# A change to a kernel

A Trainium2 kernel in raw Bass. Each change is traced through the code before it is run; then its result is given, and at the end why.

## The inputs

The reference program's inputs, by name, type and shape:

~~~text
L0_attn_x: float32 [4, 512, 128]
L0_attn_Wq: float32 [128, 128]
L0_attn_bq: float32 [128]
L0_attn_Wk: float32 [128, 128]
L0_attn_bk: float32 [128]
L0_attn_Wv: float32 [128, 128]
L0_attn_bv: float32 [128]
L0_attn_Wo: float32 [128, 128]
L0_attn_bo: float32 [128]
L0_ffn_W_r: float32 [128, 128]
L0_ffn_W_k: float32 [128, 128]
L0_ffn_W_v: float32 [128, 128]
L0_ffn_mu_r: float32 [128]
L0_ffn_mu_k: float32 [128]
L0_c: float32 [4, 128]
L0_wmod: float32 [128, 768]
~~~

## The kernel

This version passes the check below. Parts that the changes do not touch are left out, as marked.

~~~python
import struct
from contextlib import ExitStack
import concourse.bass as bass
from concourse import mybir
F32 = mybir.dt.float32
BF16 = mybir.dt.bfloat16
ACT = mybir.ActivationFunctionType
ALU = mybir.AluOpType
AX = mybir.AxisListType
P = 128
EPS = 1e-5
GATE_FLOOR = 0.25
MASKED = -1e30
ONES = struct.unpack("<f", struct.pack("<I", 0x3F803F80))[0]
def adaln_block(nc, x, Wq, bq, Wk, bk, Wv, bv, Wo, bo, W_r, W_k, W_v, mu_r, mu_k, c, wmod, out):
    B, S, E = x.shape
    D = 8
    NT = S // P
    BLK = 64
    NB = S // BLK
    REACH = P // BLK
    WIN = 2 * REACH + 1
    PAIRS = E // D // 2
    GP = 4
    NG = PAIRS // GP
    NGROUPS = B * NG
    STEPS = NGROUPS * NB
    PARTS = 3
    PRODUCTS = [(0, 0), (0, 1), (0, 2), (1, 0), (1, 1), (2, 0)]
    MAX_ROW = len(PRODUCTS)
    VW = 32
    RING = 4
    LAG = 1
    UNITS = GP * NB // 2
    WARM = 20, 7, 5, 42
    WARM_BETWEEN = 2
    WARM_ROWS = 6
    OPENING = UNITS - 1
    CAUGHT_UP = [[(UNITS - 1, UNITS), (UNITS + 1,)], [(UNITS + 2,), (UNITS + 3,)], [(UNITS + 6,), (UNITS + 7,)]]
    BETWEEN = UNITS + 4, UNITS + 5
    EXTRA = 12, 13
    ORDER = {(False, False, False): (3, 2), (False, False, True): (1, 2), (False, True, False): (3, 1), (False, True, True): (2, 0),
             (True, False, False): (2, 2), (True, False, True): (1, 2), (True, True, False): (3, 1), (True, True, True): (1, 2)}
    assert E == P and S % P == 0 and NG * GP == PAIRS and GP * VW == P
    STATS, DEVIATION, NORMAL, NORMAL_END, TURN, Q, K, V, Q_END, K_END = range(10)
    PREPARE_AT = {2: [9, 11, 12, 13, 14, 15, 17, 19, 16, 18], 3: [15, 16, 19, 20, 22, 23, 25, 29, 24, 27]}
    (COLUMNS, SPREAD, SIZE, FLOOR, SPREAD_END, SIZE_END, FLOOR_END, BIAS, TURN_WEIGHTS, GATED, FOLD, FOLD_END) = range(12)
    GATES_AT = [2, 3, 4, 5, 6, 7, 8, 9, 9, 10, 28, 30]
    OUT_TURN, OUT, STATS2, DEVIATION2, NORMAL2, NORMAL2_END, TURN2, MIX_GATE, MIX_KEY, GATE, KEY, SQUARE, VALUE, SUM = range(14)
    FINISH_AT = {0: [20, 21, 22, 23, 24, 24, 27, 28, 31, 31, 33, 33, 35, 36],
                 1: [36, 38, 39, 40, 41, 41, 44, 45, 47, 48, 49, 49, 52, 53],
                 2: [51, 53, 54, 54, 55, 55, 57, 58, 58, 60, 61, 61, 63, 64]}
    MOVES_AT = {1: [(5, Q, 1), (6, K, 1), (7, Q_END, 1), (9, K_END, 1)],
                2: [(15, Q, 0), (17, Q_END, 0), (18, K, 0), (19, K_END, 0), (20, Q, 1), (21, Q_END, 1), (22, K, 1), (23, K_END, 1)],
                3: [(24, Q, 0), (26, Q_END, 0), (27, K, 0), (28, K_END, 0), (29, Q, 1), (30, Q_END, 1), (31, K, 1), (32, K_END, 1)]}
    COPIES_AT = {2: 10, 3: 11}
    ROWS_FROM = 3 * P
    HALF = NT // 2
    FINISHES = [(0, 0, NT), (1, 0, NT), (2, 0, NT), (3, 0, HALF), (3, HALF, NT)]
    HURRIED = B - 2
    TAIL = [(3, OUT_TURN), (3, OUT), (4, OUT_TURN), (3, STATS2), (3, DEVIATION2), (4, OUT), (4, STATS2), (4, DEVIATION2),
            (3, NORMAL2), (3, TURN2), (4, NORMAL2), (3, GATE), (4, TURN2), (3, KEY), (3, SQUARE), (4, GATE), (4, KEY),
            (4, SQUARE), (3, VALUE), (3, SUM), (4, VALUE), (4, SUM)]
    WARM_END = {(4, OUT): 14, (3, TURN2): 4}
    TILES_TO = [NT, 2 * NT, 3 * NT, 3 * NT + HALF, 4 * NT]
    ctx = ExitStack()
    with ctx:
        def sb(name, shape, dt=F32):
            return ctx.enter_context(nc.sbuf_tensor(name, shape, dt))
        def sem(name):
            return ctx.enter_context(nc.semaphore(name))
# ... lines 72 to 81 left out
        cols = sb("cols", [P, 7])
# ... lines 83 to 103 left out
        xn1 = sb("xn1", [P, NT, E])
# ... lines 105 to 109 left out
        k_ops = [sb(f"k_ops{b}", [P, PAIRS, S], BF16) for b in range(B)]
        vals = [sb(f"vals{b}", [P, NB, PAIRS, VW]) for b in range(B)]
        neg_max = sb("neg_max", [P, 2, 2, NB // 4, 2, GP])
        max_rest = sb("max_rest", [P, 2, NB // 4, 2, GP])
        max_parts = sb("max_parts", [P, 2, NB // 4, 2, PARTS, GP], BF16)
        max_rows = sb("max_rows", [2 * PARTS * GP * NB // 4, 2, P], BF16)
        probs = sb("probs", [P, RING, GP, WIN * BLK])
        sums_T = sb("sums_T", [P, 2, S])
        inv = sb("inv", [P, 2, NT, 2 * GP])
        o_tok = sb("o_tok", [P, NT, E])
        o_T = sb("o_T", [P, S])
        h2 = sb("h2", [P, 1 + S])
        h2_part = xn1[:, :, :].rearrange("p t e -> p (t e)")
        mixed = sb("mixed", [P, 2, S])
        gate_r = sb("gate_r", [P, NT, E])
        k_relu = sb("k_relu", [P, S])
        k_sq = sb("k_sq", [P, S])
        h2_diff = k_sq
        y2 = k_relu[:, :].rearrange("p (t e) -> p t e", t=NT)
        ps = ctx.enter_context(nc.psum_tensor("ps", [P, 4, 2, 512], F32))
        ps_sum = ps[:, 3, 1, :]
        x_in = [sem(f"x_in{b}") for b in range(B)]
        c_in, wmod_in, wmod_rest_in, qk_w_in, v_w_in, mix_in, small_in, bo_in, out_done = (sem(n) for n in (
            "c_in", "wmod_in", "wmod_rest_in", "qk_w_in", "v_w_in", "mix_in", "small_in", "bo_in", "out_done"))
        q_in = [[sem(f"q_in{b}_{g}") for g in range(NG)] for b in range(B)]
        k_in = [[sem(f"k_in{b}_{g}") for g in range(NG)] for b in range(B)]
        copied_in = [sem(f"copied_in{b}") for b in range(B)]
        max_in = [[sem(f"max_in{n}_{blk}") for blk in range(NB // 2)] for n in range(NGROUPS)]
        MIX, SMALL, COPIES = 4 * 16, 5 * 16, 4 * 16
        MOVES = len(PRODUCTS) * 16
        OUTS = len(FINISHES) * 16
        slot_full = [sem(f"slot_full{n}") for n in range(4)]
        PLACE = {}
        (pv_done, half_set, zeroed, identF_set, band_set, rstd_set, rstd2_set, q0_cleared, k0_cleared, vals_cleared,
         vals1_cleared, vals_set, identB_set, h2_zero, c_tanh, silu_set, siluT_set, modT_set, mod2_set, cols_set, turned_set, wqk_set,
         var_set, var2_set, xn_set, xn2_set, hT_set, hi_set, mid_set, lo_set, rest_set, v0_set, v1_set, g_set,
         gates_set, bo_set, wT_set, diff_set, part_set, mixed_set, gated_set, neg_max_set, parts_set, rows_out, probs_set, sums_out, o_set,
         biased, oT_set, x1_set, h2_set, r_set, relu_set, sq_set, y_set, x2_set, pool_steps, dve_steps) = (
            sem(n) for n in (
                "pv_done half_set zeroed identF_set band_set rstd_set rstd2_set q0_cleared k0_cleared vals_cleared "
                "vals1_cleared vals_set identB_set h2_zero c_tanh silu_set siluT_set modT_set mod2_set cols_set turned_set wqk_set "
                "var_set var2_set xn_set xn2_set hT_set hi_set mid_set lo_set rest_set v0_set v1_set g_set "
                "gates_set bo_set wT_set diff_set part_set mixed_set gated_set neg_max_set parts_set rows_out probs_set sums_out o_set "
                "biased oT_set x1_set h2_set r_set relu_set sq_set y_set x2_set pool_steps dve_steps").split())
        def read_out(what, a=0, b=0):
            if what == "exp" and turned_at(a, b):
                (n, h), = turned_at(a, b)
                return rows_out, 2 * n + h + 1
            return {"c": (siluT_set, 1), "mod": (modT_set, 2), "cols": (cols_set, 5), "mod2": (mod2_set, 2),
                    "gates": (g_set, 2 * a + 2), "mixes": (wT_set, 3),
                    "max": (neg_max_set, a + 1), "xnT": (hT_set, a + 1),
                    "qk": (rest_set, b + 1) if a == 0 else (hi_set, 4 * a + 2 * b),
                    "v": (v1_set, a + 1), "rows": (rows_out, 2 * a + b + 1), "exp": (probs_set, 2 * a + b + 1),
                    "sums": (o_set, a + 1 + (b > 0)), "o": (oT_set, a + 1), "wo": (x1_set, a + 1), "xn2T": (h2_set, a + 1),
                    "r": (r_set, a + 1), "k2": (relu_set, a + 1), "v2": (y_set, a + 1)}[what]
        def full(*key):
            slot, bank, count = PLACE[key]
            return slot_full[slot], count
        def bank_of(*key):
            slot, bank, count = PLACE[key]
            return ps[:, slot, bank, :]
        def slot_of(*key):
            return ps[:, PLACE[key][0], :, :]
        def window(i):
            lo, hi = max(i - REACH, 0), min(i + REACH + 1, NB)
            return lo, hi, BLK * (lo - i + REACH), BLK * (hi - i + REACH)
        def group(n):
            return divmod(n, NG)
        def max_units(s, half):
            if s < len(CAUGHT_UP):
                return list(CAUGHT_UP[s][half])
            first = UNITS + 4 + 2 * (s - 1) + half + sum(s > extra for extra in EXTRA)
            return [u for u in range(first, first + 1 + (half and s in EXTRA)) if u < NGROUPS * UNITS]
        def split_at(s):
            return [(n, h) for n in range(1, NGROUPS) for h in range(2) if s == NB * (n - 1) + 3 + 4 * h - ((n, h) > (2, 0))]
        def turned_at(s, half):
            return [] if half else split_at(s - 1)
        def opening_at(q):
            return {2: [TURN], 5: [V], 12: [Q]}.get(q, [])
        def preparing_at(s):
            return [(1, stage) for at, stage in enumerate((K, Q_END, K_END)) if s == at] + [(b, stage) for b, steps in PREPARE_AT.items() for stage, at in enumerate(steps) if s == at]
        def moving_at(s):
            return [(b, stage, g) for b, moves in MOVES_AT.items() for at, stage, g in moves if s == at]
        def gating_at(s):
            return [stage for stage, at in enumerate(GATES_AT) if s == at]
        def finishing_at(s):
            return [(f, stage) for f, steps in FINISH_AT.items() for stage, at in enumerate(steps) if s == at]
        def passing_at(s):
            return bool({stage for b, stage in preparing_at(s) if b > 1} & {TURN, Q, K, V} or normalised_at(s)
                        or set(gating_at(s)) & {COLUMNS, SPREAD, SPREAD_END, TURN_WEIGHTS}
                        or {stage for f, stage in finishing_at(s)} & {OUT_TURN, OUT, TURN2, GATE, KEY, VALUE})
        def order_at(s):
            if s % NB == LAG or not max_units(s, 1):
                return 3, 2
            return ORDER[tuple(passing_at(t) for t in (s - 1, s, s + 1))]
        def normalised_at(s):
            found = [(n, 0, NT) for n in range(NGROUPS - 1) if s == NB * (n + 1) + 2 + (n == NGROUPS - 2)]
            return found + [(NGROUPS - 1, 0, HALF)] * (s == STEPS - 1)
        def ended_at(s):
            n, i = divmod(s, NB)
            if n == NGROUPS - 1 and i == NB // 2 - 1 + REACH:
                return [(n, 0, HALF)]
            return [(n, HALF if n == NGROUPS - 1 else 0, NT)] * (i == NB - 1)
        FULL_HIGH = slice(1, WIN, WIN - 2), slice(0, 3, 2)
        LOW_HIGH = slice(0, WIN, WIN - 1), slice(1, 3)
        LOW_FULL = slice(0, WIN - 1, WIN - 2), slice(1, 4, 2)
        LOW, HIGH = (slice(0, 1), slice(1, 2)), (slice(WIN - 1, WIN), slice(2, 3))
        def edges(i):
            return HIGH if i < REACH else LOW if i >= NB - REACH else LOW_HIGH
        def words(t):
            return t.rearrange("p a s -> p (a s)").bitcast(F32)
        def first_norm(b):
            if b == 1:
                return mean_var1[:, :, :], rstd1[:, :], xn1[:, :, :]
            return mean_var[:, 0, :, :], rstd[:, 0, :], xn[:, 0, :, :]
        def pe_program():
            held, filled_to, units, spare = {}, [0] * 4, [1], [0]
            def place(key, slot, banks):
                for old in dict.fromkeys(held[slot, n] for n in banks if (slot, n) in held):
                    pe.wait_ge(*read_out(*old))
                for n in banks:
                    held[slot, n] = key
                filled_to[slot] += 1
                PLACE[key] = slot, banks[0], filled_to[slot]
                return slot_full[slot]
            def unit(*key):
                slot = units[0] % 3
                units[0] += 1
                return ps[:, slot, :, :], place(key, slot, (0, 1))
            def bank(*key, at=(3, 0), roomy=False):
                slot, n = divmod(spare[0] % 6, 2) if roomy else at
                spare[0] += roomy
                return ps[:, slot, n, :], place(key, slot, (n,))
            def keep_warm(times, to):
                for t in range(times):
                    pe.transpose(to[:, 0:P], identF[:, :], identF[:, :])
            def turn_first(b, at=(3, 0)):
                pe.wait_ge(xn_set, NT * (b + 1))
                to, filled = bank("xnT", b, at=at)
                for t in range(NT):
                    e = pe.transpose(to[:, t * P:(t + 1) * P], first_norm(b)[2][:, t, :], identF[:, :])
                e.then_inc(filled)
            def project(b, k, at=(3, 0)):
                if k == 0:
                    pe.wait_ge(hT_set, b + 1)
                    if b == 0:
                        pe.wait_ge(wqk_set, 2)
                to, filled = bank("qk", b, k, at=at)
                pe.matmul(to, wqk[:, k, :], hT[:, b % 2, :], start=True, stop=True).then_inc(filled)
            def project_v(b, at=(3, 0)):
                if b == 0:
                    pe.wait_ge(v_w_in, 16)
                to, filled = bank("v", b, at=at)
                for i in range(NB):
                    for m in range(2):
                        e = pe.matmul(to[BLK * m:BLK * (m + 1), BLK * i:BLK * (i + 1)], hT[:, b % 2, BLK * i:BLK * (i + 1)],
                                      w_in[:, 2, :].rearrange("c (p m d) -> c m p d", m=2, d=D)[:, m, :, :],
                                      start=True, stop=True)
                e.then_inc(filled)
            def prepare(b, stage):
                if stage == TURN:
                    turn_first(b)
                elif stage in (Q, K):
                    project(b, stage - Q, at=(3, 1) if (b, stage) == (1, K) else (3, 0))
                elif stage == V:
                    project_v(b)
            def masked_in_place(to, m, half, masks):
                where, kinds = masks
                wide = to[BLK * half:BLK * (half + 1), m, 0:WIN * BLK].rearrange("p (w s) -> p w s", w=WIN)
                half_rows = slice(BLK * m, BLK * (m + 1))
                pe.matmul(wide[:, where, :], identB[half_rows, half_rows], band[half_rows, kinds, :], start=True, stop=False,
                          skip_group_check=True)
# ... lines 282 to 310 left out
            def turn_maxima(n, h, to):
                pe.wait_ge(parts_set, 2 * n + h + 1)
                return pe.transpose(to[0:2 * PARTS * GP * NB // 4, 0:P // 2].bitcast(BF16),
                                    max_parts[:, h, :, :, :, :].rearrange("p i m c a -> p (i m c a)"), identB[:, :])
# ... lines 315 to 336 left out
            def weighted_sums(s):
                n, i = divmod(s, NB)
                b, g = group(n)
                lo, hi, c0, c1 = window(i)
                pe.wait_ge(probs_set, 2 * (s + 1))
                if i == 0:
                    if g == 0:
# ... lines 344 to 346 left out
                    if n:
                        pe.wait_ge(sums_out, n)
                if n == NGROUPS - 1 and i == NB // 2 + REACH:
                    pe.wait_ge(sums_out, NGROUPS)
                for pp in range(GP):
                    e = pe.matmul(ps_sum[VW * pp:VW * (pp + 1), BLK * lo:BLK * hi], vals[b][:, i, GP * g + pp, :],
# ... lines 353 to 355 left out
            def normalise(n, t0, t1):
                pe.wait_ge(sums_out, n + 1 + (t0 > 0))
                to, filled = bank("sums", n, t0, roomy=t0 > 0)
                for t in range(t0, t1):
                    e = pe.transpose(to[:, t * P:(t + 1) * P], sums_T[:, n % 2, t * P:(t + 1) * P], identF[:, :])
                e.then_inc(filled)
# ... lines 362 to 382 left out
            def finish(f, stage):
                b, t0, t1 = FINISHES[f]
                if stage == OUT_TURN:
                    pe.wait_ge(o_set, NG * b + NG + (t0 > 0))
                    to, filled = bank("o", f, roomy=b == B - 1)
                    for t in range(t0, t1):
                        e = pe.transpose(to[:, t * P:(t + 1) * P], o_tok[:, t, :], identF[:, :])
                    e.then_inc(filled)
                elif stage == OUT:
                    pe.wait_ge(oT_set, f + 1)
                    if f == 0:
                        pe.wait_ge(gated_set, 2)
                    to, filled = bank("wo", f, roomy=b == B - 1)
                    for t in range(t0, t1):
                        e = pe.matmul(to[:, t * P:(t + 1) * P], o_T[:, t * P:(t + 1) * P], wo_gated[:, b, :],
                                      start=True, stop=True)
                    e.then_inc(filled)
                elif stage == TURN2:
                    pe.wait_ge(xn2_set, TILES_TO[f])
                    to, filled = bank("xn2T", f, roomy=b == B - 1)
                    for t in range(t0, t1):
                        e = pe.transpose(to[:, t * P:(t + 1) * P], xn[:, 1, t, :], identF[:, :])
                    e.then_inc(filled)
                elif stage == GATE:
                    pe.wait_ge(h2_set, f + 1)
                    if f == 0:
                        pe.wait_ge(wT_set, 3)
                    if b < B - 1:
                        pe.wait_ge(mixed_set, 2 * f + 1)
                    else:
                        pe.wait_ge(wT_set, 7)
                    to, filled = bank("r", f, roomy=b == B - 1)
                    for t in range(t0, t1):
                        if b < B - 1:
                            e = pe.matmul(to[:, t * P:(t + 1) * P], mixed[:, 0, t * P:(t + 1) * P], wT[:, 5, :],
                                          start=True, stop=True)
                        for before in range(2 if b == B - 1 else 0):
                            e = pe.matmul(to[:, t * P:(t + 1) * P], h2[:, 1 - before + t * P:1 - before + (t + 1) * P],
                                          wT[:, before, :], start=before == 0, stop=before == 1, skip_group_check=True)
                    e.then_inc(filled)
                elif stage == KEY:
                    if b < B - 1:
                        pe.wait_ge(mixed_set, 2 * f + 2)
                    to, filled = bank("k2", f, roomy=b == B - 1)
                    if b < B - 1:
                        e = pe.matmul(to, wT[:, 6, :], mixed[:, 1, :], start=True, stop=True)
                    for before in range(2 if b == B - 1 else 0):
                        e = pe.matmul(to[:, P * t0:P * t1], wT[:, 2 + before, :], h2[:, 1 - before + P * t0:1 - before + P * t1],
                                      start=before == 0, stop=before == 1)
                    e.then_inc(filled)
                elif stage == VALUE:
                    pe.wait_ge(sq_set, f + 1)
                    to, filled = bank("v2", f, roomy=b == B - 1)
                    for t in range(t0, t1):
                        e = pe.matmul(to[:, t * P:(t + 1) * P], k_sq[:, t * P:(t + 1) * P], wv_gated[:, b, :],
                                      start=True, stop=True)
                    e.then_inc(filled)
# ... lines 440 to 462 left out
            def passing(s):
                for b, stage in preparing_at(s):
                    if b > 1:
                        prepare(b, stage)
                for stage in gating_at(s):
                    gate(stage)
                for f, stage in finishing_at(s):
                    finish(f, stage)
                for n, t0, t1 in normalised_at(s):
                    normalise(n, t0, t1)
            def first_rows(h):
                to, filled = bank("rows", 0, h)
                turn_maxima(0, h, to[:, ROWS_FROM:]).then_inc(filled)
# ... lines 476 to 507 left out
        def act_program():
            def modulated(b):
                if b == 0:
                    act.wait_ge(modT_set, 2)
                elif b >= 2:
                    act.wait_ge(*full("v", b - 2))
                act.wait_ge(*full("xnT", b))
                act.activation(hT[:, b % 2, :], bank_of("xnT", b), ACT.Identity, bias=modT[:, 0, b:b + 1],
                               scale=modT[:, 1, b:b + 1]).then_inc(hT_set)
# ... lines 517 to 532 left out
            def split_second(b, k):
                act.wait_ge(rest_set, 2 * b + k + 1)
                act.copy(qk_parts_of[b % 2][:, k, 1, :], qk_rest[:, k, :]).then_inc(mid_set)
            def values(b):
                act.wait_ge(vals_set, 2 * (b + 1))
                act.wait_ge(*full("v", b))
                act.copy(vals[b][0:BLK, :, :, 0:D],
                         bank_of("v", b)[0:BLK, :].rearrange("p (i h d) -> p i h d", i=NB, d=D)).then_inc(v0_set)
                if b < 2:
                    act.copy(vals[b][BLK:P, :, :, 16:16 + D],
                             bank_of("v", b)[BLK:P, :].rearrange("p (i h d) -> p i h d", i=NB, d=D)).then_inc(v1_set)
            def prepare(b, stage):
                if stage == TURN:
                    modulated(b)
                elif stage in (Q, K):
                    split_first(b, stage - Q)
                elif stage == V:
                    values(b)
                elif stage in (Q_END, K_END):
                    split_second(b, stage - Q_END)
            def move_maxima(n, h):
                if n:
                    for blk in (2 * h, 2 * h + 1):
                        act.wait_ge(max_in[n - 1][blk], 16)
                act.wait_ge(*full("rows", n, h))
                act.copy(max_rows[:, h, :], bank_of("rows", n, h)[0:2 * PARTS * GP * NB // 4, ROWS_FROM:ROWS_FROM + P // 2].bitcast(BF16)).then_inc(rows_out)
            def exp_scores(s, half):
                lo, hi, c0, c1 = window(s % NB)
                if s >= RING and half == 0:
                    act.wait_ge(pv_done, s - RING + 1)
                act.wait_ge(*full("exp", s, half))
                act.activation(probs[:, s % RING, half::2, c0:c1], slot_of("exp", s, half)[:, :, c0:c1], ACT.Exp).then_inc(probs_set)
            def sums(n, t0, t1, s):
                if n >= 2:
                    act.wait_ge(*full("sums", n - 2, 0))
                act.wait_ge(pv_done, s + 1)
                act.copy(sums_T[:, n % 2, P * t0:P * t1], ps_sum[:, P * t0:P * t1]).then_inc(sums_out)
            def gate(stage):
                if stage == TURN_WEIGHTS:
                    act.wait_ge(cols_set, 5)
                    act.wait_ge(*full("mixes"))
                    act.copy(wT[:, 4, :], bank_of("mixes")[:, 2 * E:3 * E]).then_inc(wT_set)
                    for k in range(2):
                        act.copy(wT[:, 5 + k, :], bank_of("mixes")[:, k * E:(k + 1) * E]).then_inc(wT_set)
                elif stage in (FOLD, FOLD_END):
                    k = (stage - FOLD) // (FOLD_END - FOLD)
                    act.wait_ge(wT_set, 3)
                    for before in range(2):
                        act.activation(wT[:, 2 * k + before, :], wT[:, 5 + k, :], ACT.Identity,
                                       scale=cols[:, 3 + k + 2 * before:4 + k + 2 * before]).then_inc(wT_set)
            def finish(f, stage):
                b, t0, t1 = FINISHES[f]
                ts, columns = slice(t0, t1), slice(P * t0, P * t1)
                before = min(f - 1, 2)
                if stage == OUT_TURN:
                    if f:
                        act.wait_ge(*full("wo", before))
                    act.wait_ge(*full("o", f))
                    act.activation(o_T[:, columns], bank_of("o", f)[:, columns], ACT.Identity, bias=cols[:, 2:3],
                                   scale=2.0).then_inc(oT_set)
                elif stage == TURN2:
                    if f == 0:
                        act.wait_ge(h2_zero, 1)
                        act.wait_ge(mod2_set, 2)
                    else:
                        act.wait_ge(mixed_set, 2 * min(f, B - 1))
                    act.wait_ge(*full("xn2T", f))
                    act.activation(h2[:, 1 + P * t0:1 + P * t1], bank_of("xn2T", f)[:, columns], ACT.Identity,
                                   bias=modT[:, 2, b:b + 1], scale=modT[:, 3, b:b + 1]).then_inc(h2_set)
                elif stage == GATE:
                    if f:
                        act.wait_ge(y_set, before + 1)
                    act.wait_ge(*full("r", f))
                    act.activation(gate_r[:, ts, :].rearrange("p t e -> p (t e)"), bank_of("r", f)[:, columns], ACT.Tanh,
                                   scale=0.5).then_inc(r_set)
                elif stage == KEY:
                    if f:
                        act.wait_ge(x2_set, before + 1)
                    act.wait_ge(*full("k2", f))
                    act.activation(k_relu[:, columns], bank_of("k2", f)[:, columns], ACT.Relu).then_inc(relu_set)
                elif stage == SQUARE:
                    if f:
                        act.wait_ge(*full("v2", before))
                    act.wait_ge(relu_set, f + 1)
                    act.square(k_sq[:, columns], k_relu[:, columns]).then_inc(sq_set)
# ... lines 618 to 665 left out
        def dve_program():
            steps = [0]
            def step(instruction):
                instruction.then_inc(dve_steps)
                steps[0] += 1
            def deviation(source, at, u, mv, made):
                for t, tile in zip(at, source):
                    step(dve.bn_stats(stats[:, u, t, :], xt[:, tile, :]))
                dve.wait_ge(dve_steps, steps[0])
                for t in at:
                    dve.bn_aggr(mv[:, t, :], stats[:, u, t, :]).then_inc(made)
            def first_deviation(b, t0, t1):
                if t0 == 0:
                    dve.wait_ge(x_in[b], 16)
                    if b >= 2:
                        dve.wait_ge(rstd_set, b)
                        dve.wait_ge(xn_set, NT * b)
                mv, rs, to = first_norm(b)
                deviation(range(NT * b + t0, NT * b + t1), range(t0, t1), 0, mv, var_set)
            def normal(tiles, at, mv, rs, to, made):
                for t, tile in zip(at, tiles):
                    dve.tensor_scalar(to[:, t, :], xt[:, tile, :], mv[:, t, 0:1], rs[:, t:t + 1],
                                      ALU.subtract, ALU.mult).then_inc(made)
            def first_normal(b):
                dve.wait_ge(rstd_set, b + 1)
                mv, rs, to = first_norm(b)
                normal(range(NT * b, NT * (b + 1)), range(NT), mv, rs, to, xn_set)
            def rest_of(k):
                dve.wait_ge(hi_set, k + 1)
                dve.scalar_tensor_tensor(qk_rest[:, k, :], bank_of("qk", 0, k), cols[:, k:k + 1],
                                         qk_parts_of[0][:, k, 0, :], ALU.add, ALU.subtract).then_inc(rest_set)
            def low_of(k):
                dve.wait_ge(mid_set, k + 1)
                dve.tensor_tensor(qk_parts_of[0][:, k, 2, :], qk_rest[:, k, :], qk_parts_of[0][:, k, 1, :],
                                  ALU.subtract).then_inc(lo_set)
            def values(b):
                dve.wait_ge(v0_set, b + 1)
                dve.tensor_copy(vals[b][BLK:P, :, :, 16:16 + D],
                                bank_of("v", b)[BLK:P, :].rearrange("p (i h d) -> p i h d", i=NB, d=D)).then_inc(v1_set)
            def prepare(b, stage):
                if stage in (STATS, DEVIATION):
                    first_deviation(b, HALF * (stage - STATS), HALF * (stage - STATS + 1))
            def maxima(q):
                n, u = divmod(q, UNITS)
                i2, pp = divmod(u, GP)
                i = 2 * i2
                w0 = REACH - i - 1 if i < REACH else 0
                w1 = NB - i + REACH - 1 if i + 1 >= NB - REACH else WIN - 1
                h, blk = divmod(i2, NB // 4)
                if n >= 2 and pp == 0 and blk == 0:
                    dve.wait_ge(parts_set, 2 * (n - 2) + h + 1)
                dve.wait_ge(*full("max", q))
                dve.tensor_reduce(neg_max[:, n % 2, h, blk, :, pp], slot_of("max", q)[:, :, BLK * w0:BLK * (w1 + 1)], AX.X,
                                  ALU.max, negate=True).then_inc(neg_max_set)
            def sums(n, t0, t1, s):
                dve.wait_ge(*full("sums", n - 2, 0))
                dve.wait_ge(pv_done, s + 1)
                dve.tensor_copy(sums_T[:, n % 2, P * t0:P * t1], ps_sum[:, P * t0:P * t1]).then_inc(sums_out)
            def normalise(n, t0, t1):
                b, g = group(n)
# ... lines 726 to 733 left out
                dve.tensor_tensor(dst, turned[:, :, :, 0:D],
                                  inv[:, n % 2, ts, :].unsqueeze(3).to_broadcast([P, nt, 2 * GP, D]), ALU.mult).then_inc(o_set)
            def gate(stage):
                if stage == COLUMNS:
                    dve.wait_ge(*full("mod2"))
                    made = bank_of("mod2")[:, 0:2 * B].rearrange("p (k b) -> p k b", k=2)
                    dve.tensor_copy(modT[:, 2:3, :], made[:, 0:1, :]).then_inc(mod2_set)
                    dve.tensor_scalar(modT[:, 3:4, :], made[:, 1:2, :], 1.0, None, ALU.add).then_inc(mod2_set)
                elif stage in (SPREAD, SPREAD_END):
                    k = (stage - SPREAD) // (SPREAD_END - SPREAD)
                    dve.wait_ge(*full("gates", k))
                    dve.tensor_scalar(g_sign[:, k, :], bank_of("gates", k), 0.0, 0.5, ALU.is_ge, ALU.subtract).then_inc(g_set)
                elif stage in (SIZE, SIZE_END):
                    k = (stage - SIZE) // (SIZE_END - SIZE)
                    dve.wait_ge(g_set, 2 * k + 1)
                    dve.scalar_tensor_tensor(g_size[:, k, :], g_sign[:, k, :], 2.0, bank_of("gates", k), ALU.mult, ALU.mult).then_inc(g_set)
                elif stage in (FLOOR, FLOOR_END):
                    k = (stage - FLOOR) // (FLOOR_END - FLOOR)
                    dve.wait_ge(g_set, 2 * k + 2)
                    dve.scalar_tensor_tensor(g_size[:, k, :], g_size[:, k, :], GATE_FLOOR, g_sign[:, k, :], ALU.max, ALU.mult).then_inc(gates_set)
            def finish(f, stage):
                b, t0, t1 = FINISHES[f]
                ts, columns = slice(t0, t1), slice(P * t0, P * t1)
                hurried, before = b >= HURRIED, min(f - 1, 2)
                xb = xt[:, NT * b + t0:NT * b + t1, :]
                if stage == OUT:
                    dve.wait_ge(biased, b + 1)
                    dve.wait_ge(*full("wo", f))
                    dve.tensor_tensor(xb, bank_of("wo", f)[:, columns].rearrange("p (t e) -> p t e", e=E), xb,
                                      ALU.add).then_inc(x1_set)
                elif stage == STATS2:
                    if f:
                        dve.wait_ge(rstd2_set, before + 1)
                        dve.wait_ge(xn2_set, TILES_TO[before])
                    dve.wait_ge(x1_set, f + 1)
                    end = t1 if hurried else HALF
                    deviation(range(NT * b + t0, NT * b + end), range(t0, end), 1, mean_var[:, 1, :, :], var2_set)
                elif stage == DEVIATION2 and not hurried:
                    deviation(range(NT * b + HALF, NT * b + t1), range(HALF, t1), 1, mean_var[:, 1, :, :], var2_set)
                elif stage == NORMAL2 and hurried:
                    dve.wait_ge(*full("xn2T", before))
                    dve.wait_ge(rstd2_set, f + 1)
                    normal(range(NT * b + t0, NT * b + t1), range(t0, t1), mean_var[:, 1, :, :], rstd[:, 1, :], xn[:, 1, :, :], xn2_set)
                elif stage == MIX_GATE and b == HURRIED:
                    dve.wait_ge(*full("v2", f - 1))
                    dve.wait_ge(h2_set, f + 1)
                    dve.tensor_tensor(h2_diff[:, :], h2[:, 0:S], h2[:, 1:1 + S], ALU.subtract).then_inc(diff_set)
                    dve.wait_ge(*full("k2", f - 1))
                    dve.wait_ge(diff_set, f + 1)
                    for k in range(2):
                        dve.scalar_tensor_tensor(mixed[:, k, :], h2_diff[:, :], cols[:, 5 + k:6 + k], h2[:, 1:1 + S],
                                                 ALU.mult, ALU.add).then_inc(mixed_set)
                elif stage == VALUE:
                    if f:
                        dve.wait_ge(x2_set, before + 1)
                    dve.wait_ge(*full("v2", f))
                    dve.scalar_tensor_tensor(y2[:, ts, :].rearrange("p t e -> p (t e)"),
                                             gate_r[:, ts, :].rearrange("p t e -> p (t e)"), 1.0, bank_of("v2", f)[:, columns],
                                             ALU.add, ALU.mult).then_inc(y_set)
                elif stage == SUM and hurried:
                    dve.wait_ge(y_set, f + 1)
                    dve.tensor_tensor(xb, xb, y2[:, ts, :], ALU.add).then_inc(x2_set)
            dve.memset(h2[:, 0:1], 0.0).then_inc(h2_zero)
            first_deviation(0, 0, NT)
            dve.wait_ge(c_tanh, 1)
            dve.scalar_tensor_tensor(c_tmp[:, 1, :], c_tmp[:, 0, :], 1.0, c_sb[:, :], ALU.add, ALU.mult).then_inc(silu_set)
            first_normal(0)
            dve.wait_ge(*full("c"))
            dve.tensor_scalar(siluT[:, :], bank_of("c")[:, 0:B], 0.5, None, ALU.mult).then_inc(siluT_set)
            dve.wait_ge(qk_w_in, 32)
            for k, scale in enumerate((D ** -0.5, 1.0)):
                dve.tensor_scalar(wqk[:, k, :].rearrange("c (a d p) -> c a d p", a=P // (GP * D), d=D),
                                  w_in[:, k, :].rearrange("c (a p d) -> c a d p", p=GP, d=D), scale, None,
                                  ALU.mult).then_inc(wqk_set)
            dve.wait_ge(*full("mod"))
            dve.tensor_copy(modT[:, 0, :], bank_of("mod")[:, 0:B]).then_inc(modT_set)
            dve.tensor_scalar(modT[:, 1, :], bank_of("mod")[:, B:2 * B], 1.0, None, ALU.add).then_inc(modT_set)
            dve.wait_ge(*full("cols"))
            dve.tensor_scalar(cols[:, 0:1], bank_of("cols")[:, 0:1], D ** -0.5, None, ALU.mult).then_inc(cols_set)
            dve.tensor_copy(cols[:, 1:2], bank_of("cols")[:, 1:2]).then_inc(cols_set)
            dve.tensor_scalar(cols[:, 2:3], bank_of("cols")[:, 10:11], 2.0, None, ALU.mult).then_inc(cols_set)
            dve.tensor_copy(cols[:, 3:5], bank_of("cols")[:, 11:13]).then_inc(cols_set)
            dve.tensor_scalar(cols[:, 5:7], bank_of("cols")[:, 11:13], -1.0, 1.0, ALU.mult, ALU.add).then_inc(cols_set)
            first_deviation(1, 0, NT)
            dve.wait_ge(identF_set, 1)
            dve.tensor_copy(identB[:, :], identF[:, :]).then_inc(identB_set)
            dve.wait_ge(cols_set, 2)
            rest_of(0)
            rest_of(1)
# ... lines 823 to 853 left out
        def pool_program():
            steps = [0]
            def step(instruction):
                instruction.then_inc(pool_steps)
                steps[0] += 1
            def inverse_deviation(to, variance, made):
                step(pool.tensor_scalar(to, variance, EPS, None, ALU.add))
                pool.wait_ge(pool_steps, steps[0])
                pool.tensor_tensor(to, to, minus_half[:, 0:to.shape[1]], ALU.pow).then_inc(made)
            def normal(u, b, t0, t1, made):
                for t in range(t0, t1):
                    pool.tensor_scalar(xn[:, u, t, :], xt[:, NT * b + t, :], mean_var[:, u, t, 0:1], rstd[:, u, t:t + 1],
                                       ALU.subtract, ALU.mult).then_inc(made)
            def rest_of(b, k):
                pool.wait_ge(hi_set, 4 * b + 2 * k)
                pool.tensor_tensor(qk_rest[:, k, :], qk32[:, k, :], qk_parts_of[b % 2][:, k, 0, :],
                                   ALU.subtract).then_inc(rest_set)
            def low_of(b, k):
                pool.wait_ge(mid_set, 2 * b + k + 1)
                pool.tensor_tensor(qk_parts_of[b % 2][:, k, 2, :], qk_rest[:, k, :], qk_parts_of[b % 2][:, k, 1, :],
                                   ALU.subtract).then_inc(lo_set)
            def first_inverse(b):
                pool.wait_ge(var_set, NT * (b + 1))
                mv, rs, to = first_norm(b)
                inverse_deviation(rs, mv[:, :, 1], rstd_set)
            def prepare(b, stage):
                if stage == DEVIATION:
                    first_inverse(b)
                elif stage == NORMAL:
                    pool.wait_ge(rstd_set, b + 1)
                    pool.wait_ge(*full("xnT", 0 if b == 2 else b - 1))
                    normal(0, b, 0, HALF, xn_set)
                elif stage == NORMAL_END:
# ... lines 887 to 891 left out
            def split_maxima(n, h):
                nm, rest = neg_max[:, n % 2, h, :, :, :], max_rest[:, h, :, :, :]
                parts = [max_parts[:, h, :, :, part, :] for part in range(PARTS)]
                if n:
                    pool.wait_ge(*full("rows", n - 1, h))
                pool.wait_ge(neg_max_set, UNITS * n + UNITS // 2 * (h + 1))
                step(pool.tensor_copy(parts[0], nm))
                pool.wait_ge(pool_steps, steps[0])
# ... lines 900 to 902 left out
                pool.wait_ge(pool_steps, steps[0])
                pool.tensor_tensor(parts[2], rest, parts[1], ALU.subtract).then_inc(parts_set)
            def clear_vals(b):
                if b == 1:
                    pool.wait_ge(vals1_cleared, 1)
                else:
                    pool.memset(vals[b][:, :, :, :], 0.0).then_inc(vals_cleared)
                    pool.wait_ge(vals_cleared, b + 1 - (b > 0))
                for m in range(2):
                    if m:
                        pool.wait_ge(vals_set, 2 * b + 1)
                    pool.memset(vals[b][BLK * m:BLK * (m + 1), :, :, 16 * m + D:16 * m + D + 1], 1.0).then_inc(vals_set)
                pool.wait_ge(vals_set, 2 * b + 2)
            def gate(stage):
                if stage == BIAS:
                    pool.wait_ge(bo_in, 16)
                    pool.wait_ge(gates_set, 2)
                    pool.tensor_scalar(bo_rows[:, :], bo_rows[:, :], 2.0, None, ALU.mult).then_inc(gates_set)
                    pool.wait_ge(gates_set, 3)
                    pool.tensor_tensor(bo_gated[:, :, :], gates[:, :, 0, :], bo_rows[:, :].unsqueeze(1).to_broadcast([P, B, E]),
                                       ALU.mult).then_inc(bo_set)
                elif stage == GATED:
                    pool.wait_ge(wT_set, 1)
                    pool.wait_ge(mix_in, MIX)
                    pool.tensor_tensor(wo_gated[:, :, :], gates[:, :, 0, :], w_in[:, 3, :].unsqueeze(1).to_broadcast([P, B, E]),
                                       ALU.mult).then_inc(gated_set)
                    pool.tensor_tensor(wv_gated[:, :, :], gates[:, :, 1, :], wT[:, 4, :].unsqueeze(1).to_broadcast([P, B, E]),
                                       ALU.mult).then_inc(gated_set)
            def add_bias(b):
                xb = xt[:, NT * b:NT * (b + 1), :]
                pool.wait_ge(xn_set, NT * (b + 1))
                pool.wait_ge(bo_set, 1)
                pool.tensor_tensor(xb, xb, bo_gated[:, b, :].unsqueeze(1).to_broadcast([P, NT, E]), ALU.add).then_inc(biased)
            def mix(f, k):
                if f:
                    pool.wait_ge(*full(("r", "k2")[k], f - 1))
                else:
                    pool.wait_ge(*full("xnT", 1))
                pool.wait_ge(diff_set, f + 1)
                pool.wait_ge(cols_set, 5)
                if f or k:
                    pool.wait_ge(mixed_set, 2 * f + k)
                pool.tensor_scalar(h2_part, h2_diff[:, :], cols[:, 5 + k:6 + k], None, ALU.mult).then_inc(part_set)
                pool.wait_ge(part_set, 2 * f + k + 1)
                pool.tensor_tensor(mixed[:, k, :], h2_part, h2[:, 1:1 + S], ALU.add).then_inc(mixed_set)
            def finish(f, stage):
                b, t0, t1 = FINISHES[f]
                hurried, before = b >= HURRIED, min(f - 1, 2)
                xb = xt[:, NT * b:NT * (b + 1), :]
                if stage == OUT_TURN and b < B - 1:
                    add_bias(b)
                elif stage == DEVIATION2:
                    if f:
                        pool.wait_ge(xn2_set, TILES_TO[before])
                    pool.wait_ge(var2_set, TILES_TO[f])
                    inverse_deviation(rstd[:, 1, t0:t1], mean_var[:, 1, t0:t1, 1], rstd2_set)
                elif stage == NORMAL2 and not hurried:
                    pool.wait_ge(rstd2_set, f + 1)
                    if f:
                        pool.wait_ge(*full("xn2T", f - 1))
                    normal(1, b, 0, HALF, xn2_set)
                elif stage == NORMAL2_END and not hurried:
                    normal(1, b, HALF, NT, xn2_set)
                elif stage == MIX_GATE and not hurried:
                    if f:
                        pool.wait_ge(*full("v2", f - 1))
                    pool.wait_ge(h2_set, f + 1)
                    pool.tensor_tensor(h2_diff[:, :], h2[:, 0:S], h2[:, 1:1 + S], ALU.subtract).then_inc(diff_set)
                    mix(f, 0)
                elif stage == MIX_KEY and not hurried:
                    mix(f, 1)
                elif stage == SUM and not hurried:
                    pool.wait_ge(y_set, f + 1)
                    pool.tensor_tensor(xb, xb, y2[:, :, :], ALU.add).then_inc(x2_set)
            pool.memset(identF[:, :], 0.0).then_inc(zeroed)
            pool.memset(minus_half[:, :], -0.5).then_inc(half_set)
            pool.memset(fills[:, 0:1], 0.0).then_inc(half_set)
            pool.memset(fills[:, 1:2], ONES).then_inc(half_set)
            pool.memset(band[:, :, :], 0.0).then_inc(zeroed)
            pool.wait_ge(zeroed, 2)
            pool.affine_select(out=identF[:, :], in_=identF[:, :], compare_op=ALU.not_equal, fill=1.0, base=0,
                               pattern=[[-1, P]], channel_multiplier=1).then_inc(identF_set)
            clear_vals(0)
# ... lines 986 to 1023 left out
        def place_maxima(queue, n, h):
            b, g = group(n)
            count, blocks = 2 * PARTS * GP, NB // 4
            first = BLK - PARTS * D + MAX_ROW
            queue.wait_ge(rows_out, 2 * n + h + 1)
            for i in range(blocks):
                at = P * (blocks * h + i)
                queue.dma_start(q_ops[b][first:first + D * (2 * PARTS - 1) + 1:D, GP * g:GP * (g + 1), at:at + P],
                                max_rows[count * i:count * (i + 1), h, :]).then_inc(max_in[n][blocks * h + i], 16)
        def moved(queue, to, b, g, r, k, part, arrived):
            queue.dma_start(to[r:P:D, GP * g:GP * (g + 1), :],
                            qk_parts_of[b % 2][BLK * g:BLK * (g + 1), k, part, :]).then_inc(arrived, 16)
        def queries(queue, b, g, part, ready, count):
            if part == 0 and b == 0:
                queue.wait_ge(q0_cleared, 1)
            queue.wait_ge(ready, count)
            for r, product in enumerate(PRODUCTS):
                if product[0] == part:
                    moved(queue, q_ops[b], b, g, r, 0, part, q_in[b][g])
        def keys(queue, b, g, part, ready, count):
            if part == 0 and b == 0:
                queue.wait_ge(k0_cleared, 1)
            queue.wait_ge(ready, count)
            for r, product in enumerate(PRODUCTS):
                if product[1] == part:
                    moved(queue, k_ops[b], b, g, r, 1, part, k_in[b][g])
        def copy_constants(queue, b):
            for ops in (q_ops, k_ops):
                for r in range(MAX_ROW, D):
                    queue.dma_start(ops[b][r:P:D, :, :], ops[0][D - 1:P:D, :, :]).then_inc(copied_in[b], 16)
        def sp_program():
            def load_x(b):
                sp.dma_start(xt[:, NT * b:NT * (b + 1), :], x[b].rearrange("(t p) e -> p t e", p=P)).then_inc(x_in[b], 16)
            def move(b, stage, g):
                if stage == Q:
                    queries(sp, b, g, 0, hi_set, 4 * b)
                elif stage == K:
                    keys(sp, b, g, 0, hi_set, 4 * b + 2)
                elif stage == Q_END:
                    queries(sp, b, g, 1, mid_set, 2 * b + 1)
                    queries(sp, b, g, 2, lo_set, 2 * b + 1)
                elif stage == K_END:
                    keys(sp, b, g, 1, mid_set, 2 * b + 2)
                    keys(sp, b, g, 2, lo_set, 2 * b + 2)
            def store(f):
                b, t0, t1 = FINISHES[f]
                sp.wait_ge(x2_set, f + 1)
                sp.dma_start(out[b].rearrange("(t p) e -> p t e", p=P)[:, t0:t1, :],
                             xt[:, NT * b + t0:NT * b + t1, :]).then_inc(out_done, 16)
# ... lines 1073 to 1115 left out
_INS = ['L0_attn_x', 'L0_attn_Wq', 'L0_attn_bq', 'L0_attn_Wk', 'L0_attn_bk', 'L0_attn_Wv', 'L0_attn_bv',
        'L0_attn_Wo', 'L0_attn_bo', 'L0_ffn_W_r', 'L0_ffn_W_k', 'L0_ffn_W_v', 'L0_ffn_mu_r', 'L0_ffn_mu_k',
        'L0_c', 'L0_wmod']
def kernel(**inputs):
# ... lines 1120 to 1125 left out
    for name in _INS:
        a = _np.ascontiguousarray(inputs[name])
        arrays[f"in_{name}_dram"] = a
        args.append(nc.dram_tensor(f"in_{name}_dram", a.shape, _mybir.dt.from_np(a.dtype), kind="ExternalInput").ap())
    shape = inputs['L0_attn_x'].shape
    args.append(nc.dram_tensor("out_0_dram", shape, _mybir.dt.float32, kind="ExternalOutput").ap())
# ... lines 1132 to 1135 left out
~~~

## The check

Each version is built for the chip and then run in the instruction-level simulator with its race detector on. The run must end, and the outputs must be finite and agree with the reference within bounds. A version can fail by a data race, a semaphore race, a deadlock, NaN or inf, wrong values, a read of memory that it has not written, or a refusal by the build. The simulator fills memory that was never written with NaN and refuses most reads of bytes that still belong to an earlier tile.

## Change 1, to the kernel above

~~~diff
--- before.py
+++ after.py
@@ -43,13 +43,14 @@
              (True, False, False): (2, 2), (True, False, True): (1, 2), (True, True, False): (3, 1), (True, True, True): (1, 2)}
     assert E == P and S % P == 0 and NG * GP == PAIRS and GP * VW == P
     STATS, DEVIATION, NORMAL, NORMAL_END, TURN, Q, K, V, Q_END, K_END = range(10)
-    PREPARE_AT = {2: [9, 11, 12, 13, 14, 15, 17, 19, 16, 18], 3: [15, 16, 19, 20, 22, 23, 25, 29, 24, 27]}
+    PREPARE_AT = {2: [9, 11, 12, 13, 14, 15, 17, 19, 16, 18], 3: [15, 16, 19, 20, 22, 23, 25, 32, 24, 27]}
     (COLUMNS, SPREAD, SIZE, FLOOR, SPREAD_END, SIZE_END, FLOOR_END, BIAS, TURN_WEIGHTS, GATED, FOLD, FOLD_END) = range(12)
     GATES_AT = [2, 3, 4, 5, 6, 7, 8, 9, 9, 10, 28, 30]
-    OUT_TURN, OUT, STATS2, DEVIATION2, NORMAL2, NORMAL2_END, TURN2, MIX_GATE, MIX_KEY, GATE, KEY, SQUARE, VALUE, SUM = range(14)
-    FINISH_AT = {0: [20, 21, 22, 23, 24, 24, 27, 28, 31, 31, 33, 33, 35, 36],
-                 1: [36, 38, 39, 40, 41, 41, 44, 45, 47, 48, 49, 49, 52, 53],
-                 2: [51, 53, 54, 54, 55, 55, 57, 58, 58, 60, 61, 61, 63, 64]}
+    (OUT_TURN, OUT, STATS2, DEVIATION2, NORMAL2, NORMAL2_END, TURN2, MIX, MIX_GATE, MIX_KEY, GATE, KEY, SQUARE, VALUE,
+     SUM) = range(15)
+    FINISH_AT = {0: [20, 21, 22, 23, 26, 27, 28, 29, 30, 31, 31, 33, 33, 35, 36],
+                 1: [36, 38, 39, 40, 41, 42, 44, 45, 46, 47, 47, 49, 49, 52, 53],
+                 2: [51, 53, 54, 54, 55, 55, 57, 58, 58, 58, 60, 61, 61, 63, 64]}
     MOVES_AT = {1: [(5, Q, 1), (6, K, 1), (7, Q_END, 1), (9, K_END, 1)],
                 2: [(15, Q, 0), (17, Q_END, 0), (18, K, 0), (19, K_END, 0), (20, Q, 1), (21, Q_END, 1), (22, K, 1), (23, K_END, 1)],
                 3: [(24, Q, 0), (26, Q_END, 0), (27, K, 0), (28, K_END, 0), (29, Q, 1), (30, Q_END, 1), (31, K, 1), (32, K_END, 1)]}
@@ -119,7 +120,6 @@
         o_tok = sb("o_tok", [P, NT, E])
         o_T = sb("o_T", [P, S])
         h2 = sb("h2", [P, 1 + S])
-        h2_part = xn1[:, :, :].rearrange("p t e -> p (t e)")
         mixed = sb("mixed", [P, 2, S])
         gate_r = sb("gate_r", [P, NT, E])
         k_relu = sb("k_relu", [P, S])
@@ -143,13 +143,13 @@
         (pv_done, half_set, zeroed, identF_set, band_set, rstd_set, rstd2_set, q0_cleared, k0_cleared, vals_cleared,
          vals1_cleared, vals_set, identB_set, h2_zero, c_tanh, silu_set, siluT_set, modT_set, mod2_set, cols_set, turned_set, wqk_set,
          var_set, var2_set, xn_set, xn2_set, hT_set, hi_set, mid_set, lo_set, rest_set, v0_set, v1_set, g_set,
-         gates_set, bo_set, wT_set, diff_set, part_set, mixed_set, gated_set, neg_max_set, parts_set, rows_out, probs_set, sums_out, o_set,
+         gates_set, bo_set, wT_set, diff_set, mixed_set, gated_set, neg_max_set, parts_set, rows_out, probs_set, sums_out, o_set,
          biased, oT_set, x1_set, h2_set, r_set, relu_set, sq_set, y_set, x2_set, pool_steps, dve_steps) = (
             sem(n) for n in (
                 "pv_done half_set zeroed identF_set band_set rstd_set rstd2_set q0_cleared k0_cleared vals_cleared "
                 "vals1_cleared vals_set identB_set h2_zero c_tanh silu_set siluT_set modT_set mod2_set cols_set turned_set wqk_set "
                 "var_set var2_set xn_set xn2_set hT_set hi_set mid_set lo_set rest_set v0_set v1_set g_set "
-                "gates_set bo_set wT_set diff_set part_set mixed_set gated_set neg_max_set parts_set rows_out probs_set sums_out o_set "
+                "gates_set bo_set wT_set diff_set mixed_set gated_set neg_max_set parts_set rows_out probs_set sums_out o_set "
                 "biased oT_set x1_set h2_set r_set relu_set sq_set y_set x2_set pool_steps dve_steps").split())
         def read_out(what, a=0, b=0):
             if what == "exp" and turned_at(a, b):
@@ -774,15 +774,18 @@
                     dve.wait_ge(*full("xn2T", before))
                     dve.wait_ge(rstd2_set, f + 1)
                     normal(range(NT * b + t0, NT * b + t1), range(t0, t1), mean_var[:, 1, :, :], rstd[:, 1, :], xn[:, 1, :, :], xn2_set)
-                elif stage == MIX_GATE and b == HURRIED:
-                    dve.wait_ge(*full("v2", f - 1))
+                elif stage == MIX and b < B - 1:
+                    if f:
+                        dve.wait_ge(*full("v2", f - 1))
                     dve.wait_ge(h2_set, f + 1)
                     dve.tensor_tensor(h2_diff[:, :], h2[:, 0:S], h2[:, 1:1 + S], ALU.subtract).then_inc(diff_set)
-                    dve.wait_ge(*full("k2", f - 1))
+                elif stage in (MIX_GATE, MIX_KEY) and b < B - 1:
+                    k = stage - MIX_GATE
+                    if f:
+                        dve.wait_ge(*full("k2", f - 1))
                     dve.wait_ge(diff_set, f + 1)
-                    for k in range(2):
-                        dve.scalar_tensor_tensor(mixed[:, k, :], h2_diff[:, :], cols[:, 5 + k:6 + k], h2[:, 1:1 + S],
-                                                 ALU.mult, ALU.add).then_inc(mixed_set)
+                    dve.scalar_tensor_tensor(mixed[:, k, :], h2_diff[:, :], cols[:, 5 + k:6 + k], h2[:, 1:1 + S],
+                                             ALU.mult, ALU.add).then_inc(mixed_set)
                 elif stage == VALUE:
                     if f:
                         dve.wait_ge(x2_set, before + 1)
@@ -933,18 +936,6 @@
                 pool.wait_ge(xn_set, NT * (b + 1))
                 pool.wait_ge(bo_set, 1)
                 pool.tensor_tensor(xb, xb, bo_gated[:, b, :].unsqueeze(1).to_broadcast([P, NT, E]), ALU.add).then_inc(biased)
-            def mix(f, k):
-                if f:
-                    pool.wait_ge(*full(("r", "k2")[k], f - 1))
-                else:
-                    pool.wait_ge(*full("xnT", 1))
-                pool.wait_ge(diff_set, f + 1)
-                pool.wait_ge(cols_set, 5)
-                if f or k:
-                    pool.wait_ge(mixed_set, 2 * f + k)
-                pool.tensor_scalar(h2_part, h2_diff[:, :], cols[:, 5 + k:6 + k], None, ALU.mult).then_inc(part_set)
-                pool.wait_ge(part_set, 2 * f + k + 1)
-                pool.tensor_tensor(mixed[:, k, :], h2_part, h2[:, 1:1 + S], ALU.add).then_inc(mixed_set)
             def finish(f, stage):
                 b, t0, t1 = FINISHES[f]
                 hurried, before = b >= HURRIED, min(f - 1, 2)
@@ -963,14 +954,6 @@
                     normal(1, b, 0, HALF, xn2_set)
                 elif stage == NORMAL2_END and not hurried:
                     normal(1, b, HALF, NT, xn2_set)
-                elif stage == MIX_GATE and not hurried:
-                    if f:
-                        pool.wait_ge(*full("v2", f - 1))
-                    pool.wait_ge(h2_set, f + 1)
-                    pool.tensor_tensor(h2_diff[:, :], h2[:, 0:S], h2[:, 1:1 + S], ALU.subtract).then_inc(diff_set)
-                    mix(f, 0)
-                elif stage == MIX_KEY and not hurried:
-                    mix(f, 1)
                 elif stage == SUM and not hurried:
                     pool.wait_ge(y_set, f + 1)
                     pool.tensor_tensor(xb, xb, y2[:, :, :], ALU.add).then_inc(x2_set)
~~~

### Trace

1. The hunks in order:
- `PREPARE_AT[3]`: stage V moves from step 29 to 32. This touches the "v" bank, `hT[:, 1, :]` and `vals3`.
- The stage tuple gains `MIX` before `MIX_GATE`, for 15 names, and the three `FINISH_AT` lists are rewritten.
- `h2_part`, the alias of `xn1`, is removed.
- The semaphore `part_set` is removed from both the tuple and the name string.
- DVE `finish`: the subtraction into `h2_diff` goes under `stage == MIX and b < B - 1`. `MIX_GATE`/`MIX_KEY` each write one `mixed[:, k, :]`.
- Pool: `mix(f, k)` and the MIX_GATE/MIX_KEY branches are removed, with their waits on "xnT" 1, "r"/"k2", `diff_set`, `cols_set`, `mixed_set`, `part_set`, "v2" and `h2_set`.

2. Table lengths. `(OUT_TURN, ..., SUM) = range(15)` needs 15 entries per list. List 0 is 20, 21, 22, 23, 26, 27, 28, 29, 30, 31, 31, 33, 33, 35, 36: 15. List 1 is 36, 38, 39, 40, 41, 42, 44, 45, 46, 47, 47, 49, 49, 52, 53: 15. List 2 is 51, 53, 54, 54, 55, 55, 57, 58, 58, 58, 60, 61, 61, 63, 64: 15. So OUT_TURN=0, TURN2=6, MIX=7, MIX_GATE=8, MIX_KEY=9, GATE=10, KEY=11, SQUARE=12, VALUE=13, SUM=14. For f=0 MIX falls at step 29, MIX_GATE at 30, MIX_KEY and GATE at 31. The semaphore tuple and its string each lose one name in the same place, so the remaining pairs stay aligned.

3. New name: does anything else bind `MIX`? Yes. Further down in the same function body, inside `with ctx:`, stands `MIX, SMALL, COPIES = 4 * 16, 5 * 16, 4 * 16`. A `with` block opens no scope in Python, so this is the same local variable of `adaln_block`. It is 7 after the stage tuple and 64 after this line. The engine programs are closures defined later that read the variable when called, so within the printed lines they see 64. The old use `pool.wait_ge(mix_in, MIX)` still gets the 64 it wants (four DMAs of 16).

4. Consequence for DVE `finish`. `finishing_at` yields stages from `enumerate(steps)`, that is 0 to 14. The test `stage == MIX and b < B - 1` becomes `stage == 64` and is never true. At step 29, `finish(0, 7)` on DVE runs down the chain:
- 7 is not OUT (1), STATS2 (2), DEVIATION2 (3) or NORMAL2 (4).
- It is not 64, not in (8, 9), not VALUE (13) and not SUM (14).

Nothing is issued. The same holds at step 45 for f=1 and step 57 for f=2.

5. Who increments `diff_set` otherwise? Two writers existed before: DVE under `b == HURRIED`, and Pool under `stage == MIX_GATE and not hurried`. The diff rewrites the first under the dead test and deletes the second. The printed code keeps no other `.then_inc(diff_set)`. Its value stays 0.

6. Step 30, f=0, stage 8: `k = stage - MIX_GATE` is 0, and `if f` is false. Then `dve.wait_ge(diff_set, f + 1)` asks for 1 with the semaphore at 0. The Trainium skill says the VectorE queue is strict FIFO, so nothing later on DVE can pass this wait. DVE stops there, with all its later maxima and finishes unissued.

7. What follows on the others. PE at GATE for f=0 waits `mixed_set` for `2 * f + 1` = 1, and the only printed increment of `mixed_set` is the DVE instruction behind the blocked wait. `y_set` and `x2_set` do not advance, and SP `store(0)` waits `x2_set` for 1. The kernel therefore cannot end.

8. Might the missing subtraction first appear as a bad read? `h2_diff` aliases `k_sq`, unwritten by then, but the `scalar_tensor_tensor` that would read it stands after the blocked wait. It never executes, so no NaN or unwritten read arises from it.

9. Could something fault before step 30? Moved NORMAL2 for f=0: steps 26 and 27 instead of 24. Pool still waits `rstd2_set` for 1; `xn[:, 1]` has no earlier reader for f=0. PE TURN2 waits `xn2_set` for `TILES_TO[0]`, NT tiles, at step 28. The producer is earlier in the schedule and held by a semaphore, so this closes.

10. Moved V of b=3. PE reads `hT[:, 1, :]` at step 32; the last printed writer is `modulated(3)` at TURN, step 22, and no b=4 overwrites it. PE waits `hT_set` for 4 in `project(3, 0)` before, in its own order. `vals3` serves groups 6 and 7, first needed from step 48 on. The bank itself is guarded by `place`, which waits `read_out` of the old holder. No earlier fault appears.

11. The removed `cols_set` wait: DVE itself writes `cols[:, 5:7]` in its preamble, and the new reader comes about thirty steps later on the same engine, with waits and other DVE operations between. ACT waits `cols_set` for 5 at TURN_WEIGHTS, step 9, and raises `oT_set` after that; PE's OUT waits for `oT_set`, so DVE's wait on "wo" at step 21 covers those writes before the new reader. The `xnT` 1 wait protected only `h2_part`, which is gone. In any case the blocked wait comes before this reader.

12. Step choice: `passing_at` looks at `OUT_TURN, OUT, TURN2, GATE, KEY, VALUE`, none of them MIX, and `ORDER` holds all eight triples, so there is no lookup error. The left-out parts of `prepare`, `sp_program` and `weighted_sums` are not needed for the finding.

13. Weighing. The name collision is certain on every schedule: `MIX` is 64, `diff_set` stays 0, and DVE waits for 1 for ever. No data race or bad read was found ahead of it. The forecast is a hang at the DVE mix stage of the first batch, found by the simulator stopping.

Verdict before the run: it deadlocks (chance of passing: 2 in 100).

### Result

The version deadlocked.

~~~text
DeadlockException: Deadlock detected!
simulate(): machine quiescent with 22 timeline(s) still parked — deadlock:
  core 0 I-1842: parked on SemWait { wait: SyncWait { sync_type: semaphore, id: 207, ant_name: Some("mixed_set"), wait_mode: sem_ge_imm, wait_value: Some(1), wait_reg: None }, receive_overhead_ns: 12 }
  core 0 I-3554: parked on SemWait { wait: SyncWait { sync_type: semaphore, id: 165, ant_name: Some("slot_full0"), wait_mode: sem_ge_imm, wait_value: Some(51), wait_reg: None }, receive_overhead_ns: 8 }
  core 0 I-4121: parked on SemWait { wait: SyncWait { sync_type: semaphore, id: 206, ant_name: Some("diff_set"), wait_mode: sem_ge_imm, wait_value: Some(1), wait_reg: None }, receive_overhead_ns: 7 }
[cut]
~~~

## Trying a fix

Steps 3 to 6 found this: `MIX` is rebound from 7 to 64. I-4121 is the DVE wait for `diff_set` 1, and I-1842 fits PE's GATE wait for `mixed_set` 1. Renaming the stage keeps the `mix_in` count at 64 for every use.

~~~diff
--- before.py
+++ after.py
@@ -47,5 +47,5 @@
     (COLUMNS, SPREAD, SIZE, FLOOR, SPREAD_END, SIZE_END, FLOOR_END, BIAS, TURN_WEIGHTS, GATED, FOLD, FOLD_END) = range(12)
     GATES_AT = [2, 3, 4, 5, 6, 7, 8, 9, 9, 10, 28, 30]
-    (OUT_TURN, OUT, STATS2, DEVIATION2, NORMAL2, NORMAL2_END, TURN2, MIX, MIX_GATE, MIX_KEY, GATE, KEY, SQUARE, VALUE,
+    (OUT_TURN, OUT, STATS2, DEVIATION2, NORMAL2, NORMAL2_END, TURN2, MIX_DIFF, MIX_GATE, MIX_KEY, GATE, KEY, SQUARE, VALUE,
      SUM) = range(15)
     FINISH_AT = {0: [20, 21, 22, 23, 26, 27, 28, 29, 30, 31, 31, 33, 33, 35, 36],
@@ -775,5 +775,5 @@
                     dve.wait_ge(rstd2_set, f + 1)
                     normal(range(NT * b + t0, NT * b + t1), range(t0, t1), mean_var[:, 1, :, :], rstd[:, 1, :], xn[:, 1, :, :], xn2_set)
-                elif stage == MIX and b < B - 1:
+                elif stage == MIX_DIFF and b < B - 1:
                     if f:
                         dve.wait_ge(*full("v2", f - 1))
~~~

`MIX_DIFF` stays 7, so DVE subtracts at steps 29, 45 and 58, and `diff_set` reaches 1, 2 and 3 before the matching waits. `h2_set` comes from TURN2 at steps 28, 44 and 57, and orders the `cols` writes through ACT's `cols_set` wait. The "v2" and "k2" waits guard reuse of `k_sq` and `mixed`. The risk left is the moved V stage and the order in left-out lines. A pass is likely. Chance of passing: 84 in 100.

The patched version passed the check.

The run confirms that renaming the stage closes the deadlock, and that the rest of the change passes together with it; no hunk was tested alone, and the patched version was not run on a chip. The patch cures the fault and gives up no part of the change. Renaming the DMA count would also do, at each of its uses.

## Why change 1 failed

The deciding rule comes from the code and Python scoping: one function has one local of a given name, and a closure reads the value it holds when called. Before the change `MIX` was only the DMA count, and both subtractions were tested against `MIX_GATE`, so nothing collided. A chip would be harmed too: no emitted instruction increments `diff_set`, so the wait could never be met (not run).

The trace in hindsight. The forecast of a deadlock was right. Step 3 decided it, and steps 4 to 6 carried the 64 to a `diff_set` that nothing increments. Step 4 has one false number: "step 57 for f=2". In list 2, index 7 is 58; 57 is index 6, TURN2. The finding does not depend on it. The message bears out step 6 with `diff_set` waiting for 1, and step 7 with `mixed_set` waiting for 1. The patched version keeps the moved V, the later NORMAL2 and the removed `cols_set` wait, so the check found no fault in what steps 9 to 11 examine; a chip was not run.

To carry over. When a change adds a name to a long function, search the whole function for any other binding of that name, earlier or later, then evaluate each comparison with the value it holds when the closures run, especially where that branch has become the only one to increment a semaphore.
